# A change to a kernel

A Trainium2 kernel in raw Bass. Each change is traced through the code before it is run; then its result is given, and at the end why.

## The inputs

The reference program's inputs, by name, type and shape:

~~~text
L0_attn_x: float32 [4, 512, 128]
L0_attn_Wq: float32 [128, 128]
L0_attn_bq: float32 [128]
L0_attn_Wk: float32 [128, 128]
L0_attn_bk: float32 [128]
L0_attn_Wv: float32 [128, 128]
L0_attn_bv: float32 [128]
L0_attn_Wo: float32 [128, 128]
L0_attn_bo: float32 [128]
L0_attn_rel_key: float32 [256, 8]
L0_ffn_w_gate: int32 [384, 128]
L0_ffn_w_up: int32 [384, 128]
L0_ffn_w_down: int32 [128, 384]
L1_attn_qW: float32 [4, 32, 32]
L1_attn_qb: float32 [4, 32]
L1_attn_kW: float32 [4, 32, 32]
L1_attn_kb: float32 [4, 32]
L1_attn_vW: float32 [4, 32, 32]
L1_attn_vb: float32 [4, 32]
L1_attn_oW: float32 [4, 32, 32]
L1_attn_ob: float32 [4, 32]
L1_attn_J: float32 [128]
L1_ffn_gate_w: float32 [8, 128]
L1_ffn_w1: float32 [512, 8, 128]
L1_ffn_b1: float32 [8, 512]
L1_ffn_w2: float32 [128, 8, 512]
L1_ffn_b2: float32 [8, 128]
~~~

## The kernel

This version passes the check below. Parts that the changes do not touch are left out, as marked.

~~~python
import numpy as np
import concourse.bass as bass
from concourse import mybir
from contextlib import ExitStack
class Signal:
    def __init__(self, sem, per):
        self.sem, self.per = sem, per
    def at(self, batch, n):
        return batch * self.per + n
def build_sandwich(nc, X, Wq, bq, Wk, bk, Wv, bv, Wo, bo, rel_key, w_gate, w_up, w_down,
                   qW, qb, kW, kb, vW, vb, oW, ob, J, gate_w, w1, b1, w2, b2, out):
    f32, f32r, i32, u32 = mybir.dt.float32, mybir.dt.float32r, mybir.dt.int32, mybir.dt.uint32
# ... lines 13 to 15 left out
    B, S, E = X.shape
    P = 128
    T = S // P
    NREL, D = rel_key.shape
    H = E // D
# ... lines 21 to 24 left out
    NST = S // QS
    SPT = P // QS
    BPT = P // QB
    RR = QB * D
    HID = w_gate.shape[0]
    FT = HID // P
    NF, NE, _ = w1.shape
    MF = NF // P
    GH = 4
    HG = H // GH
    GR = GH * D
    KC = S // P
    NCH = HG * KC * GH
    QD = E // 4
    SCALE = float(D) ** -0.5
    DEQ = 1.0 / 127.0
    LN_EPS, QN_EPS = 1e-5, 1e-6
    MASKED = -1e30
# ... lines 43 to 49 stand in the diff
    assert HO * D == RR == 64 and HO == QB and E == P
    AM, QV, QS_BANK, B7 = 4, 5, 6, 7
    FILLS = {"H": (2, 4, 6, 8), "R": tuple(range(0, 4 * T, 2)),
# ... lines 53 to 58 stand in the diff
        other = [[] for _ in range((B + 2) * SL)]
        def put(r, first, stage, b, n, every=1):
            if 0 <= b < B:
                for k in range(n):
                    other[r * SL + first + k * every].append((stage, b))
        for r in range(B + 2):
            a, f, q = r, r - 1, r - 2
            late = 2 if q >= 1 else 0
            put(r, 0, "Q", q - 1, 5)
            if a < B:
                put(r, 0, "R", a, 4)
            put(r, 0, "A", a - 1, 6)
            put(r, 6, "N", q - 1, 2)
            if a < B:
                put(r, 6 + late, "F", f, 7)
                put(r, 13 + late, "R", a, 4)
                put(r, 17 + late, "F", f, 17)
                put(r, 34 + late, "R", a, 4)
                put(r, 34 + late, "F", f, 1)
                put(r, 38 + late, "F", f, 12)
            else:
                put(r, 6 + late, "F", f, 37)
            if a == 0:
                put(r, 1, "W", 0, 46)
# ... lines 83 to 88 stand in the diff
            if q - 1 == 1:
                put(r, 45, "N", 1, 15)
# ... lines 91 to 97 stand in the diff
        for r in range(B + 2):
            a, q = r, r - 2
            if a < B:
                yield ("A", a)
            for s in range(SL):
                now = [("A", a)] if a < B else []
                quat = [("Q", q)] if 0 <= q < B else []
# ... lines 105 to 120 stand in the diff
    fill_no, turn_no, met, scattered_by = {}, {}, {}, {}
    for stage, b in plan():
        piece = met.get((stage, b), 0)
        met[stage, b] = piece + 1
        if piece in FILLS.get(stage, ()):
            fill_no[stage, b, piece] = len(fill_no)
        if piece in TURNS.get(stage, ()):
            turn_no[stage, b, piece] = len(turn_no)
            if stage == "N" and b < LAST:
# ... lines 130 to 133 left out
    def take(stages, quat_first=False):
        begun = {}
        for stage, b in plan(quat_first):
            if stage in stages:
                if (stage, b) not in begun:
                    begun[stage, b] = stages[stage](b)
                next(begun[stage, b], None)
    ctx = ExitStack()
    with ctx:
        nc.disable_value_cache = True
        def sb(name, shape, dt=f32):
            return ctx.enter_context(nc.sbuf_tensor(name, shape, dt))
        def sem(name):
            return ctx.enter_context(nc.semaphore(name))
        ident = sb("ident", [P, P])
# ... lines 149 to 176 left out
        w1T = sb("w1T", [P, NE, NF])
# ... lines 178 to 180 left out
        b2_sb = sb("b2_sb", [NE, P])
# ... lines 182 to 191 left out
        xnT = sb("xnT", [P, S])
# ... lines 193 to 208 left out
        k_half = sb("k_half", [P, 2, S], f32r)
        q_half = sb("q_half", [P, 2, S], f32r)
        v2_two = sb("v2_two", [P, 2, T, H, D + 1])
        late = sb("late", [P, (SLOTS + 3) * S])
        head_probs = late[:, 0:SLOTS * S].rearrange("p (a s) -> p a s", a=SLOTS)
        outT2 = late[:, SLOTS * S:(SLOTS + 1) * S]
        attn2 = late[:, (SLOTS + 1) * S:(SLOTS + 2) * S].rearrange("p (t e) -> p t e", t=T)
        attnT2 = late[:, (SLOTS + 2) * S:(SLOTS + 3) * S]
        den2 = sb("den2", [P, T, GH])
        moe_h = late[:, 0:2 * MF * S].rearrange("p (a f s) -> p a f s", a=2, f=MF)
        acc = attn2
        gates_T = outT2[0:NE, :].rearrange("p (t s) -> p t s", t=T)
# ... lines 221 to 227 left out
        assert o0 + 3 * P == (SLOTS + 3) * S
        qbias_in = hid[0:1, 0, :].rearrange("a (m w o) -> a m w o", m=4, w=4)
        qbias_row = hid[0:1, 1, :].rearrange("a (m w o) -> a m w o", m=4, w=4)
# ... lines 231 to 237 stand in the diff
        gate_in = sb("gate_in", [NE, P])
        rel_rows = sb("rel_rows", [P, NREL])
        space = probsT[:].rearrange("p t o r i -> p (t o r i)")
# ... lines 241 to 244 left out
        W1, W2, W3 = NF, NF + MF * P, NF + MF * P + MF
        wc = part(4 * (W3 + P)).rearrange("p (a n) -> p a n", a=4)
# ... lines 247 to 250 left out
        yx = part(2 * P).rearrange("p (a n) -> p a n", a=2)
# ... lines 252 to 257 left out
        x_dram = [nc.dram_tensor(f"x_by_expert_{b}", [ROWS, P], f32, kind="Internal").ap() for b in range(LAST)]
        y_dram = [nc.dram_tensor(f"y_by_expert_{b}", [ROWS, P], f32, kind="Internal").ap() for b in range(LAST)]
# ... lines 260 to 262 left out
        top8 = sb("top8", [P, T, 8])
        top_idx = sb("top_idx", [P, T, 8], u32)
        top_idx_f = sb("top_idx_f", [P, T, 8])
        gates = sb("gates", [P, T, NE])
        gates2 = sb("gates2", [P, T, NE])
        top_p = sb("top_p", [P, LAST, T, 2])
# ... lines 269 to 271 left out
        before, all_ones = head_T[:, 0:P], head_T[:, P:2 * P]
# ... lines 273 to 280 left out
        ps = ctx.enter_context(nc.psum_tensor("ps", [P, 8, 512], f32))
# ... lines 282 to 302 left out
        heads_zero = sem("heads_zero")
        b7_full = sem("b7_full")
        b7_free = sem("b7_free")
# ... lines 306 to 322 left out
        attnT_ready = Signal(sem("attnT_ready"), T)
        ge_ready = Signal(sem("ge_ready"), FT)
        qnorm_ready = Signal(sem("qnorm_ready"), 2)
# ... lines 326 to 332 stand in the diff
        outT2_ready = Signal(sem("outT2_ready"), HG)
        turned2_ps = Signal(sem("turned2_ps"), HG)
        attn2_ready = Signal(sem("attn2_ready"), HG)
# ... lines 336 to 338 left out
        gatesT_ps = Signal(sem("gatesT_ps"), 1)
        gatesT_ready = Signal(sem("gatesT_ready"), 1)
        accb_ps = Signal(sem("accb_ps"), 1)
        acc_ready = Signal(sem("acc_ready"), 1)
# ... lines 343 to 360 left out
        hb_ready = Signal(sem("hb_ready"), NT)
        hv_ready = Signal(sem("hv_ready"), NT)
        tanh_ready = Signal(sem("tanh_ready"), NT)
        hx_ready = Signal(sem("hx_ready"), NT)
# ... lines 365 to 367 left out
        y_gathered = [sem(f"y_gathered{b}") for b in range(LAST)]
# ... lines 369 to 374 left out
        def _(sp):
# ... lines 376 to 378 left out
            sp.dma_start(x_all[:, 0, :, :], X[0].rearrange("(t p) e -> p t e", p=P)).then_inc(ld_x, 16)
# ... lines 380 to 387 left out
            for hh in range(2):
                for i in range(QB):
                    sp.dma_start(q_bias_rep[hh * RR + i * D:hh * RR + (i + 1) * D, :],
                                 bq.rearrange("(z c d) -> z d c", z=2, d=D)[hh],
                                 allow_slow_non_contiguous=True).then_inc(ld_bias, 16)
            for b in range(1, B):
                sp.dma_start(x_all[:, b, :, :], X[b].rearrange("(t p) e -> p t e", p=P)).then_inc(ld_x, 16)
# ... lines 395 to 401 left out
            sp.dma_start(b2_sb[:], b2).then_inc(ld_moe, 16)
            sp.dma_start(w1_in, w1.rearrange("(m p) e d -> p m e d", p=P)).then_inc(ld_moe, 16)
            sp.dma_start(w2_in[:], w2).then_inc(ld_moe, 16)
            for m, w in enumerate(MATS):
                for c in range(4):
                    rows = slice(c * QD, (c + 1) * QD)
                    for p0, n, by in ([(0, 4, 1)], [(0, 2, 2), (1, 2, 2)], [(0, 2, 1), (2, 2, 1)],
                                      [(i, 1, 1) for i in range(4)])[c]:
                        w0 = c ^ p0
# ... lines 411 to 450 stand in the diff
                    sp.wait_ge(av_ps.sem, av_ps.at(B, 0))
                    sp.dma_start(b2_rep, b2.rearrange("(a e) d -> a e d", a=1).broadcast_to([P, NE, P])
                                 ).then_inc(ld_b2, 16)
# ... lines 454 to 460 left out
                for j in range(NX):
# ... lines 462 to 464 left out
                    if n >= 0:
                        sp.wait_ge(yx_ready.sem, yx_ready.at(b, n + 1))
                        sp.dma_start(y_dram[b][n * P:(n + 1) * P, :], yx[:, (b * NT + n) % 2, :]
# ... lines 468 to 473 left out
            def sums(b):
# ... lines 475 to 477 left out
                yield
            def all_experts(b):
                for _ in range(NE):
# ... lines 481 to 487 stand in the diff
            done = [0]
            def step(ins):
                done[0] += 1
                ins.then_inc(pool_step, 1)
                pool.wait_ge(pool_step, done[0])
            step(pool.memset(ident[:], 0.0))
            step(pool.affine_select(out=ident[:], in_=ident[:], compare_op=ALU.not_equal, fill=1.0,
# ... lines 495 to 497 left out
            for r in (0, RR):
                m = eighth_mask[r:r + RR, :]
                step(pool.affine_select(out=m, in_=m, compare_op=ALU.is_ge, fill=0.0,
                                        base=0, pattern=[[-D, QB]], channel_multiplier=1))
                step(pool.affine_select(out=m, in_=m, compare_op=ALU.is_ge, fill=0.0,
                                        base=D - 1, pattern=[[D, QB]], channel_multiplier=-1))
# ... lines 504 to 528 left out
            def relative(b):
                for t in range(T):
                    pool.wait_ge(b7_free, fill_no["H", b, 4] + 1)
                    if b * T + t >= 2:
                        pool.wait_ge(scores_ready.sem, scores_ready.at(b, SPT * (t - 1)))
                    pool.tensor_tensor(
# ... lines 535 to 538 left out
                        op=ALU.mult).then_inc(qwide_ready.sem, 1)
                    for _ in range(4):
                        yield
            def attention(b):
# ... lines 543 to 545 left out
                pool.memset(probs[:, :, P:S], 0.0).then_inc(probs_zero.sem, 1)
                yield
            def weights(b):
                for _ in range(45):
                    yield
# ... lines 551 to 557 stand in the diff
                if b == 0:
                    pool.wait_ge(b7_free, fill_no["R", LAST, 4 * T - 2] + 1)
                    pool.memset(all_ones, 1.0)
                    step(pool.memset(before, 1.0))
# ... lines 562 to 567 left out
                for _ in range(RANKED - 2):
                    yield
                if b == LAST:
                    return
                for _ in range(2):
# ... lines 573 to 580 left out
            def by_expert(b):
# ... lines 582 to 599 left out
            def sums(b):
# ... lines 601 to 612 left out
        def copy_pT(eng, copy, o, done, b, n):
# ... lines 614 to 617 left out
            copy(probsT[:, 0:c, o, :, (n % SPT) * QB:(n % SPT + 1) * QB],
                 ps[:, 2 * (n % 2) + o, 0:c * P].rearrange("p (c r i) -> p c r i", r=2 * HO, i=QB)
                 ).then_inc(done.sem, 1)
        def prep_copy(eng, copy, n, done):
# ... lines 622 to 635 left out
            last.then_inc(done, 1)
        @block.scalar
        def _(act):
            def copy(o, i):
                return nc.scalar.activation(o, i, ACT.Copy)
# ... lines 641 to 650 left out
            for r in range(0, P, RR):
                for i in range(QB):
                    c = S - QB - NREL + 1 + i
                    rows = slice(r + i * D, r + (i + 1) * D)
                    act.dma_start(toep[rows, c:c + NREL], rel_rows[rows, :]).then_inc(toep_dma, 16)
# ... lines 656 to 658 left out
            def full(stage, b, piece):
                act.wait_ge(b7_full, fill_no[stage, b, piece] + 1)
            bank7 = ps[:, B7, :]
            def head(b):
# ... lines 663 to 665 left out
                copy(head_T[:], bank7).then_inc(b7_free, 1)
# ... lines 667 to 671 left out
                nc.scalar.activation(qT[:], bank7, ACT.Identity, bias=q_bias[:]).then_inc(b7_free, 1)
# ... lines 673 to 676 left out
                nc.scalar.activation(kT_far_two[:, b % 2, :], bank7, ACT.Identity, bias=far_bias[:]
                                     ).then_inc(b7_free, 1)
# ... lines 679 to 683 left out
                copy(v_two[:, b % 2, :, :, 0:D], bank7.rearrange("p (t h d) -> p t h d", t=T, d=D)
                     ).then_inc(b7_free, 1)
# ... lines 686 to 728 left out
            def ffn(b):
# ... lines 730 to 732 left out
                copy(xnT[:], bank7).then_inc(b7_free, 1)
# ... lines 734 to 747 left out
                copy(xnT[:], bank7).then_inc(b7_free, 1)
                yield
                nc.scalar.preload_act_table_set("natural_log_exp_and_others")
                for w in range(2):
# ... lines 752 to 756 left out
                    nc.scalar.activation(lin_sq, bank7, ACT.Square, bias=qbias_col[:, 1 - w:2 - w]
                                         ).then_inc(b7_free, 1)
# ... lines 759 to 761 left out
                    nc.scalar.activation(lin_sq, bank7, ACT.Ln, bias=eps_col[:]).then_inc(b7_free, 1)
                    act.wait_ge(b7_free, fill_no["F", b, 29 + 4 * w] + 1)
# ... lines 764 to 767 left out
                copy(v2_two[:, b % 2, :, :, 0:D], bank7.rearrange("p (t h d) -> p t h d", t=T, d=D)
                     ).then_inc(b7_free, 1)
                yield
            def quat(b):
                banks = quat_banks(b)
                for i in range(NCH):
                    act.wait_ge(s2_ready.sem, s2_ready.at(b, i + 1))
                    if b * NCH + i >= SLOTS:
                        act.wait_ge(av2_ps.sem, av2_ps.at(b, i // GH - 1))
                    nc.scalar.activation(head_probs[:, i % SLOTS, :], ps[:, banks[i % len(banks)], :], ACT.Exp,
                                         bias=j_bias[:]).then_inc(e2_ready.sem, 1)
                    yield
            def norm(b):
                yield
                full("N", b, 0)
                copy(attnT2, bank7).then_inc(b7_free, 1)
                for _ in range(7):
                    yield
                full("N", b, 7)
                copy(xnT[:], bank7).then_inc(b7_free, 1)
                yield
                yield
# ... lines 790 to 800 stand in the diff
                    n = j - 1
                    if 0 <= n < NT:
                        act.wait_ge(up_ps.sem, up_ps.at(b, n + 1))
                        if b * NT + n >= 3:
# ... lines 805 to 828 stand in the diff
        @block.vector
        def _(dve):
            chain = [0]
# ... lines 832 to 835 left out
            def full(stage, b, piece):
                dve.wait_ge(b7_full, fill_no[stage, b, piece] + 1)
            bank7 = ps[:, B7, :]
            def copy(o, i):
                return nc.vector.tensor_copy(o, i)
            nc.vector.memset(ps[:, AM, :], 0.0).then_inc(rep_ready, 1)
            dve.wait_ge(ld_attn, 9 * 16)
            copy(rel_first, rel_in[:, 0:1, :].broadcast_to([P, H, D])).then_inc(rep_ready, 1)
            copy(rel_rep, rel_in[:].unsqueeze(2).broadcast_to([P, NREL // P, QS, D])).then_inc(rep_ready, 1)
            for z in range(2):
                copy(wq_rep[:, :, z, :, :],
                     w_qkvo[:, 0, z * RR:(z + 1) * RR].rearrange("p (c d) -> p c d", d=D)
                     .unsqueeze(2).broadcast_to([P, HO, QB, D])).then_inc(rep_ready, 1)
            dve.wait_ge(rel_copied, 1)
            copy(toep[:, 0:NREL], rel_rows[:, 0:1].broadcast_to([P, NREL])).then_inc(toep_base, 1)
            copy(toep[:, NREL:S], rel_rows[:, NREL - 1:NREL].broadcast_to([P, S - NREL])).then_inc(toep_base, 1)
# ... lines 852 to 891 left out
            def spread_xn(x, no):
                if no in scattered_by:
                    dve.wait_ge(scattered.sem, scattered.at(scattered_by[no], 0))
                for t in range(T):
                    nc.vector.tensor_scalar(xn[:, t, :], x[:, t, :], moments[:, t, 0:1], rstd[:, t:t + 1],
                                            ALU.subtract, ALU.mult).then_inc(xn_ready, 1)
            def add_normed(x, y, no, free):
# ... lines 899 to 908 left out
                if free:
                    carried.then_inc(b7_free, 1)
# ... lines 911 to 918 left out
            def token_tiles(bank):
                return ps[:, bank, :].rearrange("p (t e) -> p t e", t=T)
            def head(b):
                dve.wait_ge(ld_x, 16 * (1 if b == 0 else B))
# ... lines 923 to 927 left out
            def relative(b):
                if b == 0:
                    dve.wait_ge(ld_bias, 2 * QB * 16)
                for t in range(T):
                    for half in range(2):
# ... lines 933 to 944 left out
                        last.then_inc(b7_free, 1)
                        yield
            SIGN = {0: "+---", 1: "+++-", 2: "+-++", 3: "++-+"}
            def weights(b):
                dve.wait_ge(ld_ffn, 3 * 16)
                nc.vector.tensor_scalar(wf_in, wi_in[:], DEQ, None, ALU.mult).then_inc(wf_ready, 1)
                for k in range(NPREP):
# ... lines 952 to 959 left out
                    elif k < 16:
# ... lines 961 to 964 left out
                        nc.vector.tensor_tensor(out=w_quat[:, m, :, :], in0=w_quat[:, m, :, :],
                                                in1=signs[:].unsqueeze(2).broadcast_to([P, 4, QD]),
                                                op=ALU.mult).then_inc(signs_done, 1)
# ... lines 968 to 996 left out
            def divide_tile(b, t):
                dve.wait_ge(turned_ps.sem, turned_ps.at(b, t + 1))
                divide(AM, attn[:].rearrange("p (k g d) -> p k g d", g=GH, d=D),
                       den[:].rearrange("p (k g) -> p k g", g=GH)).then_inc(attn_ready.sem, 1)
# ... lines 1001 to 1026 left out
            def ffn(b):
# ... lines 1028 to 1033 left out
                for f in range(FT):
                    yield
                    dve.wait_ge(ge_ready.sem, ge_ready.at(b, f + 1))
                    nc.vector.scalar_tensor_tensor(out=hid[:, f, :], in0=hid[:, f, :], scalar=1.0,
                                                   in1=bank7, op0=ALU.add, op1=ALU.mult).then_inc(b7_free, 1)
# ... lines 1039 to 1041 left out
                    nc.vector.scalar_tensor_tensor(out=hid[:, f, :], in0=hid[:, f, :], scalar=0.5,
                                                   in1=bank7, op0=ALU.mult, op1=ALU.mult).then_inc(b7_free, 1)
# ... lines 1044 to 1051 left out
                for w, (half, done) in enumerate(((k_half, k_half_ready), (q_half, q_half_ready))):
                    dve.wait_ge(qnorm_ready.sem, qnorm_ready.at(b, w + 1))
                    if b >= 1:
                        for hg in range(HG):
                            spread = (k_spread, q_spread)[w][hg]
                            dve.wait_ge(spread.sem, spread.at(b, 0))
# ... lines 1058 to 1060 left out
                    nc.vector.tensor_tensor(out=half[:, 1, :], in0=lin, in1=half[:, 0, :].bitcast(f32),
                                            op=ALU.subtract).then_inc(done.sem, 1)
                    for _ in range(4):
                        yield
            def quat(b):
                for hg in range(HG):
                    for _ in range(18 if hg == 0 else 14):
                        yield
                    dve.wait_ge(av2_ps.sem, av2_ps.at(b, KC * (hg + 1)))
                    copy(outT2, ps[:, QV, :]).then_inc(outT2_ready.sem, 1)
                    yield
                    yield
                    if hg == 0 and b >= 1:
                        full("N", b - 1, 0)
                    dve.wait_ge(turned2_ps.sem, turned2_ps.at(b, hg + 1))
                    divide(QV, attn2.rearrange("p t (k g d) -> p t k g d", g=GH, d=D)[:, :, hg, :, :],
                           den2[:]).then_inc(attn2_ready.sem, 1)
            def norm(b):
# ... lines 1079 to 1082 left out
                yield from add_normed(x, token_tiles(B7), turn_no["N", b, 7], True)
# ... lines 1084 to 1097 left out
                step(nc.vector.tensor_tensor(out=router[:], in0=router_e[:], in1=per_token(router_s[:, :, 0:1]),
                                             op=ALU.mult))
                carry_wait().then_inc(b7_free, 1)
                for t in range(T):
                    last = nc.vector.max(top8[:, t, :], router[:, t, :])
                step(last)
                carry_wait()
                for t in range(T):
                    last = nc.vector.max_index(top_idx[:, t, :], top8[:, t, :], router[:, t, :])
# ... lines 1107 to 1110 left out
                for j, g in enumerate((gates, gates2)):
# ... lines 1112 to 1114 left out
                if b == LAST:
                    for j, g in enumerate((gates, gates2)):
                        last = nc.vector.tensor_tensor(out=g[:], in0=g[:], in1=per_token(top8[:, :, j:j + 1]),
                                                       op=ALU.mult)
                    step(last)
                    nc.vector.tensor_tensor(out=gates[:], in0=gates[:], in1=gates2[:], op=ALU.add
# ... lines 1121 to 1127 stand in the diff
                yield
                full("N", b, 14)
                found = bank7[:, 0:T * NE].rearrange("p (t e) -> p t e", t=T)
                totals = bank7[:, T * NE:(T + 1) * NE]
                work = router[:].rearrange("p t e -> p (t e)").rearrange("p (e n) -> p e n", e=NE)
                step(nc.vector.tensor_tensor(out=work, in0=totals.unsqueeze(2).broadcast_to([P, NE, S // P]),
                                             in1=steps[:].unsqueeze(1).broadcast_to([P, NE, S // P]), op=ALU.is_gt))
                step(nc.vector.tensor_reduce(n_of, work, axis=AXX, op=ALU.add))
                step(nc.vector.tensor_tensor(out=sums_in, in0=n_of.unsqueeze(1).broadcast_to([P, NE, NE]),
                                             in1=up_to, op=ALU.mult))
                step(nc.vector.tensor_reduce(tiles_to, sums_in, axis=AXX, op=ALU.add))
                step(nc.vector.tensor_tensor(out=n_of, in0=tiles_to, in1=n_of, op=ALU.subtract))
                step(nc.vector.scalar_tensor_tensor(out=rank, in0=n_of.unsqueeze(1).broadcast_to([P, T, NE]),
                                                    scalar=float(P), in1=found, op0=ALU.mult, op1=ALU.add))
                nc.vector.tensor_tensor(out=gates[:], in0=gates[:], in1=rank, op=ALU.mult)
                step(nc.vector.tensor_tensor(out=gates2[:], in0=gates2[:], in1=rank, op=ALU.mult))
                nc.vector.tensor_reduce(row_f[:, :, 0], gates[:], axis=AXX, op=ALU.add).then_inc(b7_free, 1)
# ... lines 1145 to 1150 left out
                nc.vector.tensor_scalar(tile_at[:, b, :], e_of, float(NE - 1), None, ALU.min
                                        ).then_inc(tiles_ready.sem, 1)
                yield
# ... lines 1154 to 1160 stand in the diff
                                                       ).then_inc(hx_ready.sem, 1)
                    if j < NT:
                        dve.wait_ge(xT_ps.sem, xT_ps.at(b, j + 1))
                        copy(xgT[:, (b * NT + j) % 2, :], ps[:, 3, 0:P]).then_inc(xgT_ready.sem, 1)
                    n = j - 3
                    if 0 <= n < NT:
# ... lines 1167 to 1177 stand in the diff
                        nc.vector.scalar_tensor_tensor(out=hv[:, (b * NT + n) % 2, :], in0=hv[:, (b * NT + n) % 2, :],
                                                       scalar=1.0 / GELU_C, in1=hb[:, n % 3, :],
                                                       op0=ALU.add, op1=ALU.mult).then_inc(hv_ready.sem, 1)
                    yield
            def finish(x, y, part_y):
# ... lines 1183 to 1185 left out
                for t in range(T):
                    last = nc.vector.tensor_scalar(part_y[:, t, :], y[:, t, :], moments[:, t, 0:1],
                                                   rstd[:, t:t + 1], ALU.subtract, ALU.mult)
                step(last)
                nc.vector.tensor_tensor(out=x, in0=x, in1=part_y, op=ALU.add).then_inc(x_final.sem, 1)
            def sums(b):
                yield
                dve.wait_ge(y_gathered[b], 16 * 2 * T)
                for t in range(T):
                    last = nc.vector.tensor_scalar(acc_x[:, t, :], y_got[b % 2][:, t, 0, :], top_p[:, b, t, 0:1], None,
                                                   ALU.mult)
                step(last)
                for t in range(T):
                    last = nc.vector.scalar_tensor_tensor(out=acc_x[:, t, :], in0=y_got[b % 2][:, t, 1, :],
                                                          scalar=top_p[:, b, t, 1:2], in1=acc_x[:, t, :],
                                                          op0=ALU.mult, op1=ALU.add)
                step(last)
                yield from finish(x_all[:, b, :, :], acc_x, y_x)
# ... lines 1204 to 1220 stand in the diff
            take({"H": head, "R": relative, "W": weights, "A": attention, "F": ffn, "Q": quat, "N": norm,
                  "X": by_expert, "C": sums, "D": all_experts})
        @block.tensor
        def _(pe):
            mm = nc.tensor.matmul
# ... lines 1226 to 1228 left out
            def fill(stage, b, piece):
                if fill_no[stage, b, piece]:
                    pe.wait_ge(b7_free, fill_no[stage, b, piece])
            def turn(bank, no):
                for t in range(T):
                    pe.wait_ge(xn_ready, T * no + t + 1)
                    last = nc.tensor.transpose(ps[:, bank, t * P:(t + 1) * P], xn[:, t, :], ident[:])
                return last
            def project(bank, w, which, src):
                mm(ps[:, bank, :], bias_pick[:], bias_hl[:, which, :].unsqueeze(1).broadcast_to([P, T, P]),
                   start=True, stop=False, skip_group_check=True)
                for t in range(T):
                    last = mm(ps[:, bank, t * P:(t + 1) * P], src[:, t * P:(t + 1) * P], w,
# ... lines 1242 to 1247 left out
            mm(ps[:, 0, NREL:NREL + 1], rel_first, ident[:, 0:1], start=True, stop=True).then_inc(rel_ps, 1)
            def head(b):
# ... lines 1250 to 1256 left out
                mm(bank7, w_qkvo[:, 0, :], head_T[:], start=True, stop=True).then_inc(b7_full, 1)
# ... lines 1258 to 1260 left out
                mm(bank7, w_qkvo[:, 1, :], head_T[:], start=True, stop=True).then_inc(b7_full, 1)
# ... lines 1262 to 1281 left out
            def weights(b):
# ... lines 1283 to 1313 left out
                mm(ps[:, QV, 0:1], ones[:], j_sum[:], start=True, stop=True).then_inc(bias_ps, 1)
# ... lines 1315 to 1322 left out
                mm(ps[:, 6, P:2 * P], ones[:], row[:, 3, :], start=False, stop=True).then_inc(bias_ps, 1)
# ... lines 1324 to 1326 left out
            def scores(b, n):
                t = n // SPT
                if n % SPT == 0:
                    pe.wait_ge(qwide_ready.sem, qwide_ready.at(b, t + 1))
                    pe.wait_ge(b7_free, fill_no["R", b, 4 * t + 2] + 1)
# ... lines 1332 to 1379 left out
            def attention(b):
# ... lines 1381 to 1383 left out
                def attn_T(t):
                    pe.wait_ge(attn_ready.sem, attn_ready.at(b, t + 1))
                    nc.tensor.transpose(ps[:, AM, 0:P], attn[:], ident[:]).then_inc(attnT_ps.sem, 1)
# ... lines 1387 to 1389 left out
                pe.wait_ge(b7_free, fill_no["H", b, 8] + 1)
# ... lines 1391 to 1416 left out
            def ffn(b):
# ... lines 1418 to 1430 left out
                for f in range(FT):
                    for piece, w in ((7, wgT), (9, wuT)):
                        fill("F", b, piece + 4 * f)
                        mm(bank7, w[:, f * P:(f + 1) * P], xnT[:], start=True, stop=True).then_inc(b7_full, 1)
# ... lines 1435 to 1450 left out
                for piece, w in ((27, 1), (31, 0)):
                    fill("F", b, piece)
                    mm(bank7, wq2[:, w, :], xnT[:], start=True, stop=True).then_inc(b7_full, 1)
# ... lines 1454 to 1456 left out
                    mm(bank7, same_part[:], lin_sq, start=True, stop=True).then_inc(b7_full, 1)
# ... lines 1458 to 1460 left out
                for t in range(T):
                    last = mm(bank7[:, t * P:(t + 1) * P], xnT[:, t * P:(t + 1) * P], wq2[:, 2, :],
# ... lines 1463 to 1465 left out
            def quat(b):
                banks = quat_banks(b)
                R = len(banks)
                pe.wait_ge(b7_free, fill_no["F", b, 35] + 1)
                if b >= 1:
                    pe.wait_ge(e2_ready.sem, e2_ready.at(b, 0))
                if R > 1:
                    pe.wait_ge(pT_dve.sem, pT_dve.at(B, 0))
                    pe.wait_ge(pT_act.sem, pT_act.at(B, 0))
                for i in range(NCH + 5):
                    hg, kc, g = i // (KC * GH), i // GH % KC, i % GH
                    if i < NCH:
                        if i % (KC * GH) == 0:
                            pe.wait_ge(k_spread[hg].sem, k_spread[hg].at(b + 1, 0))
# ... lines 1480 to 1486 stand in the diff
                    if i >= 19 and (i - 19) % (KC * GH) == 0:
                        pe.wait_ge(outT2_ready.sem, outT2_ready.at(b, (i - 19) // (KC * GH) + 1))
                        turn_out(QV, outT2).then_inc(turned2_ps.sem, 1)
                    yield
            def values(b, j):
                hg, kc = j // KC, j % KC
                pe.wait_ge(e2_ready.sem, e2_ready.at(b, GH * (j + 1)))
                if kc == 0 and b + hg:
                    pe.wait_ge(attn2_ready.sem, attn2_ready.at(b, hg))
                for g in range(GH):
                    last = mm(ps[32 * g:32 * g + D + 1, QV, :], v2_two[:, b % 2, kc, hg * GH + g, :],
                              head_probs[:, (GH * j + g) % SLOTS, :], start=(kc == 0), stop=(kc == KC - 1))
                last.then_inc(av2_ps.sem, 1)
            def norm(b):
                fill("N", b, 0)
                pe.wait_ge(attn2_ready.sem, attn2_ready.at(b, HG))
                for t in range(T):
                    last = nc.tensor.transpose(bank7[:, t * P:(t + 1) * P], attn2[:, t, :], ident[:])
# ... lines 1505 to 1507 left out
                fill("N", b, 2)
# ... lines 1509 to 1512 left out
                turn(B7, turn_no["N", b, 7]).then_inc(b7_full, 1)
# ... lines 1514 to 1527 left out
                for t in range(T + 1):
                    o = bank7[:, t * NE:(t + 1) * NE]
                    for u in range(min(t, T)):
                        last = mm(o, all_ones, both[:, u, :], start=(u == 0), stop=(t == T and u == t - 1),
                                  skip_group_check=True)
                    if t < T:
                        last = mm(o, before, both[:, t, :], start=(t == 0), stop=True, skip_group_check=True)
                last.then_inc(b7_full, 1)
                yield
            def by_expert(b):
                for j in range(NX):
                    if j < NT:
# ... lines 1540 to 1542 left out
                        nc.tensor.transpose(ps[:, 3, 0:P], xg[:, j % 3, :], ident[:]).then_inc(xT_ps.sem, 1)
                    n = j - 1
                    if 0 <= n < NT:
                        pe.wait_ge(xgT_ready.sem, xgT_ready.at(b, n + 1))
                        pe.wait_ge(wc_ready.sem, wc_ready.at(b, n + 1))
                        if b * NT + n >= 2:
                            pe.wait_ge(hb_ready.sem, hb_ready.at(b, n - 1))
                        for m in range(MF):
                            last = mm(ps[:, 1 + (b * NT + n) % 2, m * P:(m + 1) * P], wc[:, (b * NT + n) % 4, m * P:(m + 1) * P],
                                      xgT[:, (b * NT + n) % 2, :], start=True, stop=True)
# ... lines 1553 to 1559 stand in the diff
                            last = mm(ps[:, AM, 0:P], hb[:, n % 3, m * P:(m + 1) * P],
                                      wc[:, (b * NT + n) % 4, W1 + m * P:W1 + (m + 1) * P], start=(m == 0), stop=(m == MF - 1))
                        last.then_inc(down_ps.sem, 1)
                    yield
            def all_experts(b):
                def up(e):
                    for m in range(MF):
# ... lines 1567 to 1600 stand in the diff
_INS = ['L0_attn_x', 'L0_attn_Wq', 'L0_attn_bq', 'L0_attn_Wk', 'L0_attn_bk', 'L0_attn_Wv', 'L0_attn_bv',
        'L0_attn_Wo', 'L0_attn_bo', 'L0_attn_rel_key', 'L0_ffn_w_gate', 'L0_ffn_w_up', 'L0_ffn_w_down',
        'L1_attn_qW', 'L1_attn_qb', 'L1_attn_kW', 'L1_attn_kb', 'L1_attn_vW', 'L1_attn_vb', 'L1_attn_oW',
        'L1_attn_ob', 'L1_attn_J', 'L1_ffn_gate_w', 'L1_ffn_w1', 'L1_ffn_b1', 'L1_ffn_w2', 'L1_ffn_b2']
def kernel(**inputs):
    import numpy as _np
    import concourse.bacc as _bacc
    from concourse import mybir as _mybir
    from concourse.bass_utils import run_bass_kernel_spmd as _run
# ... lines 1610 to 1620 left out
~~~

## The check

Each version is built for the chip and then run in the instruction-level simulator with its race detector on. The run must end, and the outputs must be finite and agree with the reference within bounds. A version can fail by a data race, a semaphore race, a deadlock, NaN or inf, wrong values, a read of memory that it has not written, or a refusal by the build. The simulator fills memory that was never written with NaN and refuses most reads of bytes that still belong to an earlier tile.

## Change 1, to the kernel above

~~~diff
--- before.py
+++ after.py
@@ -43,7 +43,8 @@
     TWO_PI = 2.0 * np.pi
     GELU_C, GELU_S = 0.044715, float(np.sqrt(2.0 / np.pi))
     NB = 4
-    NUP = 3
+    UP_BANKS, DOWN_BANKS = (0, 5), (6, 7)
+    NUP = len(UP_BANKS)
     SLOTS = 2 * GH
     NT = (2 * S + NE * (P - 1)) // P
     ROWS = NT * P
@@ -53,6 +54,7 @@
              "F": (0, 5, 7, 9, 11, 13, 15, 17, 19, 25, 27, 29, 31, 33, 35), "N": (0, 2, 7, 9, 14)}
     RANKED = 14
     LAST = B - 1
+    BY_GELU = LAST - 1
     NX = NT + 4
     def plan(quat_first=False):
         SL = 2 * NST
@@ -83,6 +85,7 @@
             if a + 1 < B:
                 put(r, 50, "H", a + 1, 10)
                 put(r, 60, "R", a + 1, 4)
+            put(r, 52, "S", f, 1)
             put(r, SL - 1, "S", f, 1)
             if q - 1 == 0:
                 put(r, 52, "N", 0, 15)
@@ -91,7 +94,7 @@
                 put(r, 16, "X", 0, NX, 2)
             if q - 1 == 2:
                 put(r, 8, "N", 2, 15)
-                put(r, 12, "X", 1, NX, 2)
+                put(r, 6, "X", 1, NX, 3)
                 put(r, 24, "C", 0, 1)
                 put(r, 44, "C", 0, 2)
         yield from [("H", 0)] * 10 + [("R", 0)] * 4
@@ -105,16 +108,16 @@
                 yield from quat + now if quat_first else now + quat
                 yield from other[r * SL + s]
         yield from [("Q", LAST)] * 5
-        for k in range(max(NX, RANKED)):
-            if k < RANKED:
-                yield ("N", LAST)
-            if k < NX:
+        for k in range(RANKED):
+            yield ("N", LAST)
+            if k >= RANKED - 2:
                 yield ("X", LAST - 1)
         for k in range(NE):
             yield ("D", LAST)
-            if k in (0, 2, 3):
+            yield from [("X", LAST - 1)] * 3
+            if k in (0, 1, 2):
                 yield ("C", LAST - 2)
-            if k in (1, 4, 5):
+            if k in (5, 6, 7):
                 yield ("C", LAST - 1)
         yield ("D", LAST)
     TURNS = {"H": (2,), "F": (5, 25), "N": (7,)}
@@ -231,7 +234,7 @@
         j_row, j_turn = hid[0:1, 2, 0:P], hid[0:1, 2, P:2 * P]
         with ExitStack() as shared:
             k_parts = shared.enter_context(nc.sbuf_tensor("k_parts", [P, HG, S], f32r))
-            q_heads = shared.enter_context(nc.sbuf_tensor("q_heads", [P, 2, GH, S], f32r))
+            q_parts = shared.enter_context(nc.sbuf_tensor("q_parts", [P, HG, S], f32r))
         w2_in = sb("w2_in", [P, NE, NF])
         wi_in = sb("wi_in", [P, 3, HID], i32)
         b1_in = sb("b1_in", [NE, NF])
@@ -326,7 +329,7 @@
         k_half_ready = Signal(sem("k_half_ready"), 1)
         q_half_ready = Signal(sem("q_half_ready"), 1)
         k_spread = [Signal(sem(f"k_spread{hg}"), 16 * 4) for hg in range(HG)]
-        q_spread = [Signal(sem(f"q_spread{hg}"), 16 * 4 * GH) for hg in range(HG)]
+        q_spread = [Signal(sem(f"q_spread{hg}"), 16 * 4) for hg in range(HG)]
         s2_ready = Signal(sem("s2_ready"), NCH)
         e2_ready = Signal(sem("e2_ready"), NCH)
         av2_ps = Signal(sem("av2_ps"), HG * KC)
@@ -411,40 +414,27 @@
                         sp.dma_start(w_quat[rows, m, p0:p0 + (n - 1) * by + 1:by, :],
                                      w[w0:w0 + (n - 1) * by + 1:by].rearrange("w d o -> d w o")
                                      ).then_inc(ld_quat, 16)
-            def spread_q(b, hg):
+            def spread_group(b, hg):
+                if b:
+                    sp.wait_ge(s2_ready.sem, s2_ready.at(b - 1, (hg + 1) * GH * KC))
                 for c in range(4):
-                    for g in range(GH):
-                        to = c * GR + g * D
-                        at = hg * GR + g * D
-                        sp.dma_start(q_heads[to:to + D, hg % 2, g, :].bitcast(f32),
-                                     q_half[at:at + D, c % 2, :].bitcast(f32)
-                                     ).then_inc(q_spread[hg].sem, 16)
+                    for half, parts, which, done in ((k_half, k_parts, c // 2, k_spread), (q_half, q_parts, c % 2, q_spread)):
+                        sp.dma_start(parts[c:P:4, hg, :].bitcast(f32),
+                                     half[hg * GR:(hg + 1) * GR, which, :].bitcast(f32)).then_inc(done[hg].sem, 16)
             sp.wait_ge(heads_zero, 1)
             for b in range(LAST):
                 sp.dma_start(x_dram[b].rearrange("(p n) d -> p (n d)", p=P),
-                             q_heads[:].rearrange("p a g s -> p (a g s)")[:, 0:ROWS].bitcast(f32)
+                             q_parts[:].rearrange("p a s -> p (a s)")[:, 0:ROWS].bitcast(f32)
                              ).then_inc(rows_zero, 16)
             def spread(b):
                 if b == 0:
                     sp.wait_ge(rows_zero, 16 * LAST)
-                else:
-                    sp.wait_ge(s2_ready.sem, s2_ready.at(b, 0))
                 sp.wait_ge(k_half_ready.sem, k_half_ready.at(b, 1))
-                for hg in range(HG):
-                    for c in range(4):
-                        sp.dma_start(k_parts[c * GR:(c + 1) * GR, hg, :].bitcast(f32),
-                                     k_half[hg * GR:(hg + 1) * GR, c // 2, :].bitcast(f32)
-                                     ).then_inc(k_spread[hg].sem, 16)
                 sp.wait_ge(q_half_ready.sem, q_half_ready.at(b, 1))
-                for hg in range(2):
-                    spread_q(b, hg)
-                yield
-            def quat(b):
-                for hg in range(2, HG):
-                    for _ in range(17 if hg == 2 else GH * KC):
-                        yield
-                    sp.wait_ge(s2_ready.sem, s2_ready.at(b, (hg - 1) * GH * KC))
-                    spread_q(b, hg)
+                for hg in range(HG - 1):
+                    spread_group(b, hg)
+                yield
+                spread_group(b, HG - 1)
                 yield
             def by_expert(b):
                 if b == 0:
@@ -481,7 +471,7 @@
                     yield
                 store(b)
                 yield
-            take({"S": spread, "Q": quat, "X": by_expert, "C": sums, "D": all_experts})
+            take({"S": spread, "X": by_expert, "C": sums, "D": all_experts})
             sp.wait_ge(x_stored.sem, x_stored.at(B, 0))
         @block.gpsimd
         def _(pool):
@@ -551,7 +541,7 @@
                 pool.wait_ge(prep_dve, NPREP // 2)
                 pool.wait_ge(prep_act, (NPREP + 1) // 2)
                 pool.wait_ge(toep_dma, 16 * 2 * QB)
-                pool.memset(q_heads[:].bitcast(f32), 0.0).then_inc(heads_zero, 1)
+                pool.memset(q_parts[:].bitcast(f32), 0.0).then_inc(heads_zero, 1)
             def norm(b):
                 for _ in range(2):
                     yield
@@ -790,11 +780,13 @@
                 yield
                 act.wait_ge(router_in.sem, router_in.at(b, 1))
                 nc.scalar.activation(router_e[:], router[:], ACT.Exp).then_inc(router_exp.sem, 1)
+                if b == LAST:
+                    nc.scalar.preload_act_table_set("gelu_apprx_tanh_and_others")
                 yield
             def by_expert(b):
                 for j in range(NX):
                     n = j - 2
-                    if 0 <= n < NT:
+                    if 0 <= n < NT and b != BY_GELU:
                         act.wait_ge(hv_ready.sem, hv_ready.at(b, n + 1))
                         nc.scalar.activation(hv[:, (b * NT + n) % 2, :], hv[:, (b * NT + n) % 2, :], ACT.Tanh, scale=GELU_C * GELU_S
                                              ).then_inc(tanh_ready.sem, 1)
@@ -805,24 +797,24 @@
                             act.wait_ge(down_ps.sem, down_ps.at(b, n - 2))
                         for m in range(MF):
                             last = nc.scalar.activation(hb[:, n % 3, m * P:(m + 1) * P],
-                                                        ps[:, 1 + (b * NT + n) % 2, m * P:(m + 1) * P], ACT.Identity,
+                                                        ps[:, 1 + (b * NT + n) % 2, m * P:(m + 1) * P],
+                                                        ACT.Gelu_apprx_tanh if b == BY_GELU else ACT.Identity,
                                                         bias=wc[:, (b * NT + n) % 4, W2 + m:W2 + m + 1])
                         last.then_inc(hb_ready.sem, 1)
                     yield
             def all_experts(b):
-                nc.scalar.preload_act_table_set("gelu_apprx_tanh_and_others")
                 for e in range(NE):
-                    if e == 1:
-                        act.wait_ge(gatesT_ps.sem, 1)
-                        copy(gates_T, ps[0:NE, 3, :].rearrange("p (t s) -> p t s", t=T)
-                             ).then_inc(gatesT_ready.sem, 1)
                     for m in range(MF):
                         n = e * MF + m
                         act.wait_ge(moe_h_ps.sem, n + 1)
                         if e >= 2 and m == 0:
                             act.wait_ge(moe_y_ps.sem, e - 1)
-                        nc.scalar.activation(moe_h[:, e % 2, m, :], ps[:, n % NUP, :], ACT.Gelu_apprx_tanh,
+                        nc.scalar.activation(moe_h[:, e % 2, m, :], ps[:, UP_BANKS[n % NUP], :], ACT.Gelu_apprx_tanh,
                                              bias=b1T[:, m, e:e + 1]).then_inc(moe_h_ready.sem, 1)
+                    if e == 0:
+                        act.wait_ge(gatesT_ps.sem, 1)
+                        copy(gates_T, ps[0:NE, DOWN_BANKS[1], :].rearrange("p (t s) -> p t s", t=T)
+                             ).then_inc(gatesT_ready.sem, 1)
                     yield
             take({"H": head, "W": weights, "A": attention, "F": ffn, "Q": quat, "N": norm, "X": by_expert,
                   "D": all_experts})
@@ -1121,7 +1113,8 @@
                                             ).then_inc(gates_ready.sem, 1)
                     yield
                     return
-                nc.vector.tensor_scalar(top_p[:, b, :, :], top8[:, :, 0:2], 0.5, None, ALU.mult)
+                nc.vector.tensor_scalar(top_p[:, b, :, :], top8[:, :, 0:2], 1.0 if b == BY_GELU else 0.5, None,
+                                        ALU.mult)
                 nc.vector.tensor_tensor(out=both, in0=gates[:], in1=gates2[:], op=ALU.add
                                         ).then_inc(ranked_in.sem, 1)
                 yield
@@ -1154,7 +1147,7 @@
             def by_expert(b):
                 for j in range(NX):
                     n = j - 2
-                    if 0 <= n < NT:
+                    if 0 <= n < NT and b != BY_GELU:
                         dve.wait_ge(tanh_ready.sem, tanh_ready.at(b, n + 1))
                         nc.vector.scalar_tensor_tensor(out=hb[:, n % 3, :], in0=hv[:, (b * NT + n) % 2, :], scalar=1.0,
                                                        in1=hb[:, n % 3, :], op0=ALU.add, op1=ALU.mult
@@ -1167,11 +1160,12 @@
                         dve.wait_ge(down_ps.sem, down_ps.at(b, n + 1))
                         if b * NT + n >= 2:
                             dve.wait_ge(y_stored[(b * NT + n) % 2], 16 * ((b * NT + n) // 2))
-                        nc.vector.scalar_tensor_tensor(out=yx[:, (b * NT + n) % 2, :], in0=wc[:, (b * NT + n) % 4, W3:W3 + P], scalar=2.0,
+                        nc.vector.scalar_tensor_tensor(out=yx[:, (b * NT + n) % 2, :], in0=wc[:, (b * NT + n) % 4, W3:W3 + P],
+                                                       scalar=1.0 if b == BY_GELU else 2.0,
                                                        in1=ps[:, AM, 0:P], op0=ALU.mult, op1=ALU.add
                                                        ).then_inc(yx_ready.sem, 1)
                     n = j - 1
-                    if 0 <= n < NT:
+                    if 0 <= n < NT and b != BY_GELU:
                         dve.wait_ge(hb_ready.sem, hb_ready.at(b, n + 1))
                         step(nc.vector.tensor_tensor(out=hv[:, (b * NT + n) % 2, :], in0=hb[:, n % 3, :], in1=hb[:, n % 3, :],
                                                      op=ALU.mult))
@@ -1204,17 +1198,17 @@
                 yield
             def all_experts(b):
                 dve.wait_ge(accb_ps.sem, 1)
-                copy(acc, token_tiles(3)).then_inc(acc_ready.sem, 1)
+                copy(acc, token_tiles(DOWN_BANKS[1])).then_inc(acc_ready.sem, 1)
                 dve.wait_ge(acc_ready.sem, 1)
                 for e in range(NE):
+                    yield
                     dve.wait_ge(moe_y_ps.sem, e + 1)
                     for t in range(T):
                         last = nc.vector.scalar_tensor_tensor(
-                            out=acc[:, t, :], in0=ps[:, 5 + e % 2, t * P:(t + 1) * P],
+                            out=acc[:, t, :], in0=ps[:, DOWN_BANKS[e % 2], t * P:(t + 1) * P],
                             scalar=gates[:, t, e:e + 1], in1=acc[:, t, :], op0=ALU.mult, op1=ALU.add)
                     last.then_inc(moe_y_used.sem, 1)
                     dve.wait_ge(moe_y_used.sem, e + 1)
-                    yield
                 for _ in finish(x_all[:, b, :, :], acc, y_out):
                     pass
                 yield
@@ -1480,7 +1474,8 @@
                             pe.wait_ge(q_spread[hg].sem, q_spread[hg].at(b + 1, 0))
                         if i >= R:
                             pe.wait_ge(e2_ready.sem, e2_ready.at(b, i - R + 1))
-                        mm(ps[:, banks[i % R], :], k_parts[:, hg, kc * P:(kc + 1) * P], q_heads[:, hg % 2, g, :],
+                        rows = slice(g * GR, (g + 1) * GR)
+                        mm(ps[:, banks[i % R], :], k_parts[rows, hg, kc * P:(kc + 1) * P], q_parts[rows, hg, :],
                            start=True, stop=True).then_inc(s2_ready.sem, 1)
                     if 5 <= i < NCH + 5 and i % GH == 1:
                         values(b, (i - 5) // GH)
@@ -1553,7 +1548,10 @@
                         last.then_inc(up_ps.sem, 1)
                     n = j - 3
                     if 0 <= n < NT:
-                        pe.wait_ge(hx_ready.sem, hx_ready.at(b, n + 1))
+                        if b == BY_GELU:
+                            pe.wait_ge(hb_ready.sem, hb_ready.at(b, n + 1))
+                        else:
+                            pe.wait_ge(hx_ready.sem, hx_ready.at(b, n + 1))
                         if b * NT + n:
                             pe.wait_ge(yx_ready.sem, yx_ready.at(b, n))
                         for m in range(MF):
@@ -1567,34 +1565,38 @@
                         n = e * MF + m
                         if n >= NUP:
                             pe.wait_ge(moe_h_ready.sem, n - NUP + 1)
-                        mm(ps[:, n % NUP, :], w1T[:, e, m * P:(m + 1) * P], xnT[:], start=True, stop=True
+                        mm(ps[:, UP_BANKS[n % NUP], :], w1T[:, e, m * P:(m + 1) * P], xnT[:], start=True, stop=True
                            ).then_inc(moe_h_ps.sem, 1)
                 def down(e):
                     pe.wait_ge(moe_h_ready.sem, (e + 1) * MF)
+                    if e == 1:
+                        pe.wait_ge(acc_ready.sem, 1)
                     if e >= 2:
                         pe.wait_ge(moe_y_used.sem, e - 1)
                     for t in range(T):
                         for m in range(MF):
-                            last = mm(ps[:, 5 + e % 2, t * P:(t + 1) * P],
+                            last = mm(ps[:, DOWN_BANKS[e % 2], t * P:(t + 1) * P],
                                       moe_h[:, e % 2, m, t * P:(t + 1) * P], w2T[:, m, e, :],
                                       start=(m == 0), stop=(m == MF - 1))
                     last.then_inc(moe_y_ps.sem, 1)
                 pe.wait_ge(e2_ready.sem, e2_ready.at(B, 0))
-                pe.wait_ge(hb_ready.sem, hb_ready.at(LAST, 0))
+                pe.wait_ge(attn2_ready.sem, attn2_ready.at(B, 0))
                 up(0)
+                pe.wait_ge(b7_free, fill_no["N", LAST, 9] + 1)
                 pe.wait_ge(gates_ready.sem, 1)
                 for t in range(T):
-                    last = nc.tensor.transpose(ps[0:NE, 3, t * P:(t + 1) * P], gates[:, t, :], ident[:])
+                    last = nc.tensor.transpose(ps[0:NE, DOWN_BANKS[1], t * P:(t + 1) * P], gates[:, t, :], ident[:])
                 last.then_inc(gatesT_ps.sem, 1)
                 pe.wait_ge(gatesT_ready.sem, 1)
                 for t in range(T):
-                    last = mm(ps[:, 3, t * P:(t + 1) * P], gates_T[:, t, :], b2_sb[:], start=True, stop=True)
+                    last = mm(ps[:, DOWN_BANKS[1], t * P:(t + 1) * P], gates_T[:, t, :], b2_sb[:], start=True, stop=True)
                 last.then_inc(accb_ps.sem, 1)
                 for e in range(NE):
+                    yield
                     if e + 1 < NE:
                         up(e + 1)
                     down(e)
-                    yield
+                yield
             take({"H": head, "R": relative, "W": weights, "A": attention, "F": ffn, "Q": quat, "N": norm,
                   "X": by_expert, "D": all_experts},
                  quat_first=True)
~~~

### Trace

**1. Hunks in order.**
- Constants: `UP_BANKS=(0,5)`, `DOWN_BANKS=(6,7)`, NUP 3→2, `BY_GELU=LAST-1`.
- Plan: an extra "S" piece at slot 52; X(1) at 6 step 3; the tail interleaves X(LAST-1) and C with D.
- `q_heads` [P,2,GH,S] becomes `q_parts` [P,HG,S]; `q_spread` per goes to 64.
- SP: `spread_group` replaces `spread_q` and SP `quat`. Pool memsets `q_parts`.
- ACT: Gelu for batch BY_GELU, the table preload moves into `norm`, the `gates_T` copy moves to e==0 and bank 7.
- DVE: factors 0.5/2.0 become 1.0 for BY_GELU, the hv/hx work is skipped, the D pieces shift by one yield.
- PE: 32-row score matmuls, an hb_ready wait, new banks and waits in `all_experts`.

**2. Shapes.** E=P=128, HO=QB and HO*D=64. Outputs `32*g : 32*g+D+1` with four `c` blocks of GR rows filling 128 partitions give GR=32, D=8, H=16, HG=4. The four N placements and "q-1==2" in the last round are consistent with B=4 and LAST=3. With KC=4, NCH=64=SL.

**3. Is the score still the same sum?** `parts[c:P:4, hg, :]` receives half row r=g*8+d at partition 4r+c = 32g+4d+c. Head g thus owns partitions 32g..32g+31, which is `rows = slice(g*GR,(g+1)*GR)`. Component c uses k `c // 2` and q `c % 2`, as before. Both sides of the DMA are 32×512. The strided partition is dim 0, the dimension from which a DMA takes its partitions. In the scores the zeros in q_heads only masked the other heads, so the scores no longer need them.

**4. Legality and row-tile collisions.** Start partitions 0/32/64/96 are valid row tiles. The Trainium skill (PSUM) warns that different row tiles must not write one bank at once. Chunk i writes `banks[i % R]`; for i>=R the PE first waits `e2_ready.at(b, i - R + 1)`, meaning ACT has read chunk i-R from that bank. Chunks in flight therefore hold different banks. With R=1 each one waits for the previous exp. `values` uses all 128 rows and writes bank 5.

**5. Overwriting parts.** For b=1, hg=0 SP waits `s2_ready.at(0,16)`, after the 16 matmuls of group 0; hg=3 waits 64. The DVE rewrite of k_half/q_half waits `spread.at(b,0)`=64b on every hg. Each group gets four DMAs of 16, so that means all have landed. The next batch's DMAs need the half-ready signals, which follow that wait, so 64b cannot be met by later increments.

**6. Can the SP queue stall?** In round r, F(r-1) ends at or before slot 51 (late=2: 40..51). The S piece at 52 finds its half signals due. It also needs s2_ready(r-2,48), issued at slot 47, and the piece at slot 63 needs 64, issued by Q at that slot before `other`. Group 3 is first read at i=48 of the next round. In round 4, X(0)'s last piece also falls at slot 52, behind S; nothing S waits for depends on it.

**7. Zero rows and space.** NE=8 is implied by top8 use and the C indices up to 7; then NT=(1024+1016)//128=15 and ROWS=1920 ≤ HG*S=2048, so the x_dram source slice fits. SP waits `heads_zero` before reading, and `spread(0)` waits `rows_zero` before overwriting. The shared region shrinks from 24 KiB to 16 KiB at the same base, so the new overlay is a subset of the old one. Pool's memset keeps its waits on preparation.

**8. X(1) at 6,9,...,60.** NX=19, last piece at 6+54=60, inside the round. N(1) ended at slot 59 of round 4. X(1) overlapped N(2) at 8..22 before the change too.

**9. X(2) arithmetic.** The old path made 2·gelu, with bias times 2.0 and top_p 0.5; the new path makes gelu with 1.0 and 1.0. All three agree on `b == BY_GELU`. Does anything wait on the dropped hv/tanh/hx increments? The printed waits of ACT, DVE and PE are all guarded. The Pool lines are left out. hb slot n%3: ACT waits down_ps(n-2), counting tiles through n-3. PE waits hb_ready(n+1). Up bank reuse waits hb_ready(n-1).

**10. Activation table.** The preload follows the router Exp in ACT's norm, at the eleventh `next` (index 10). The first X(2) piece is at k=12 and the first Gelu at k=13. Tanh of X(1) is finished by then. This closes.

**11. Tail counts.** X(2) gets 2 pieces, then 3 per D: 20 after k=5, which covers 19. C(2) starts after them in k=5. There are nine D calls. PE: call 1 runs the preamble, calls 2..9 run bodies e=0..7. DVE: likewise, with `finish` in call 9. ACT: e=0..7 in calls 1..8. SP: eight yields, then the store in call 9.

**12. Does D block itself?** PE up(0): n=2 waits moe_h_ready 1 and n=3 waits 2, both from ACT call 1. Then gatesT_ps, the ACT copy, accb_ps and the DVE copy. Call 2: n=7 waits 6, supplied by ACT e=1. ACT e=2 waits moe_y_ps 1 from down(0). down(1) waits acc_ready before bank 7 is overwritten; down(2) waits moe_y_used 1 from DVE call 2. Last: down(7) waits moe_y_used 6, DVE call 7. No cycle.

**13. Bank handovers.** Banks 0 and 6: `e2_ready.at(B,0)`. Bank 5: the added `attn2_ready.at(B,0)`, set by DVE's last QV read. Bank 7: `fill_no["N", LAST, 9] + 1`; LAST runs 14 pieces, 0..13, so piece 9 is its final fill. X(2) holds 1, 2, 3 and AM=4, disjoint from D, which is why the dropped hb_ready(LAST,0) wait is not missed. up(0) no longer needs X(2) finished.

**14. SBUF of X(2) beside D and C(1).** D writes `late` (moe_h, outT2 and attn2 among its parts). X(1) already ran beside Q(3), which uses those same parts, so X buffers there would already have clashed. yx and wc are in `space`. C(1) now overlaps X(2); C(0) already overlapped X(1) with the same acc_x and y_x, but where `y_got[1]` lies is left out. Is y_stored ambiguous while X(2) stores? DVE waits `16 * ((b*NT+n)//2)` before refilling yx, so a store of one parity follows completion of the earlier ones.

**15. Weighing.** No printed line yields a fault. The riskiest new accesses are bank 5 as an up bank, closed by the `attn2_ready.at(B,0)` wait, and the 32-row matmuls, closed by the `e2_ready` wait per bank. Residual doubt lies in y_got[1]'s placement and the unseen Pool waits. The forecast is that the version passes.

Verdict before the run: it passes the check (chance of passing: 77 in 100).

### Result

The version passed the check. It also gave the right result on a Trainium2 chip.

## Why change 1 passed

A near version deadlocked:

~~~text
DeadlockException: Deadlock detected!
simulate(): machine quiescent with 41 timeline(s) still parked — deadlock:
  Core 0: PE waits for ACT, ACT waits for PE.
  Core 0: PE is stuck at I-13862 (Matmult, kernel.py:1593): gatesT_ready (Sem168) is 0 and must be >= 1. ACT I-46
~~~

From that version to this one:

~~~diff
--- before.py
+++ after.py
@@ -118,8 +118,7 @@
             if k in (0, 1, 2):
                 yield ("C", LAST - 2)
-            if k in (6, 7):
+            if k in (5, 6, 7):
                 yield ("C", LAST - 1)
         yield ("D", LAST)
-        yield ("C", LAST - 1)
     TURNS = {"H": (2,), "F": (5, 25), "N": (7,)}
     fill_no, turn_no, met, scattered_by = {}, {}, {}, {}
@@ -806,8 +805,4 @@
             def all_experts(b):
                 for e in range(NE):
-                    if e == 1:
-                        act.wait_ge(gatesT_ps.sem, 1)
-                        copy(gates_T, ps[0:NE, DOWN_BANKS[1], :].rearrange("p (t s) -> p t s", t=T)
-                             ).then_inc(gatesT_ready.sem, 1)
                     for m in range(MF):
                         n = e * MF + m
@@ -817,4 +812,8 @@
                         nc.scalar.activation(moe_h[:, e % 2, m, :], ps[:, UP_BANKS[n % NUP], :], ACT.Gelu_apprx_tanh,
                                              bias=b1T[:, m, e:e + 1]).then_inc(moe_h_ready.sem, 1)
+                    if e == 0:
+                        act.wait_ge(gatesT_ps.sem, 1)
+                        copy(gates_T, ps[0:NE, DOWN_BANKS[1], :].rearrange("p (t s) -> p t s", t=T)
+                             ).then_inc(gatesT_ready.sem, 1)
                     yield
             take({"H": head, "W": weights, "A": attention, "F": ffn, "Q": quat, "N": norm, "X": by_expert,
@@ -1203,4 +1202,5 @@
                 dve.wait_ge(acc_ready.sem, 1)
                 for e in range(NE):
+                    yield
                     dve.wait_ge(moe_y_ps.sem, e + 1)
                     for t in range(T):
@@ -1210,5 +1210,4 @@
                     last.then_inc(moe_y_used.sem, 1)
                     dve.wait_ge(moe_y_used.sem, e + 1)
-                    yield
                 for _ in finish(x_all[:, b, :, :], acc, y_out):
                     pass
@@ -1594,8 +1593,9 @@
                 last.then_inc(accb_ps.sem, 1)
                 for e in range(NE):
+                    yield
                     if e + 1 < NE:
                         up(e + 1)
                     down(e)
-                    yield
+                yield
             take({"H": head, "R": relative, "W": weights, "A": attention, "F": ffn, "Q": quat, "N": norm,
                   "X": by_expert, "D": all_experts},
~~~

The tail of `plan()` now puts three X(2) pieces after each of the first eight D pieces, and each engine issues its pieces in that order. The easiest break is a wait inside one D piece that only a later D piece of another engine can meet.

In PE's first D piece, `pe.wait_ge(gatesT_ready.sem, 1)` needs ACT's `copy(gates_T, ...)`. The passing version has it under `if e == 0:` before ACT's first yield, so of the D work only PE's `up(0)` and transposes and ACT's own `e == 0` activations precede it.

The near version had it under `e == 1`, after three X pieces. At j=2 ACT waits for `up_ps.at(b, 2)`, whose matmuls PE issues only after its first D piece. That is the reported cycle: PE at a Matmult with `gatesT_ready` 0. ACT's side is cut off in the message, so the j=2 wait is likely.

PE's `yield` before `up(e + 1)` prevents a second cycle: in piece 1, `up(1)` at n=6 needs `moe_h_ready` 5, from ACT's second D piece (not run). DVE's `yield` then keeps `moe_y_ps` 1 out of its first piece (not run).

The old kernel also copied at `e == 1`, but all of X(2) preceded D. The rule, that a cross-engine wait must not need a piece that its producer can reach only past a wait on the waiting engine's own later pieces, comes from the code; the message confirms the cycle.

The trace in hindsight. The forecast was right. Step 12 decided it, with step 11's call counts: it places the ACT copy in call 1 and `up(1)` in call 2. It tests D alone, though, and never runs the three X pieces between calls, where the near version locked.

Step 10 is false in "at the eleventh `next` (index 10)": three yields follow the xnT copy of index 8, so Exp and the preload run at index 11, the twelfth, still before X at k=12.

Step 8 is false in "overlapped N(2) at 8..22 before the change too": X(1) then began at slot 12, so the overlap was 12..22.

Step 14 left `y_got[1]` open and step 9 the Pool waits, both on left-out lines; the simulator and chip results show no fault there for this run.

To carry over. When one stage's pieces are interleaved with another's in a shared issue plan, check for each cross-engine wait that its producer stands in the same or an earlier piece, counting the other stage's waits that lie between.
